# A change to a kernel

A Trainium2 kernel in raw Bass. Each change is traced through the code before it is run; then its result is given, and at the end why.

## The inputs

From the reference program:

~~~python
kernel_name = 'mk_flamingo_gated_d1_seqx_r4_439fe1'
~~~

The reference program's inputs, by name, type and shape:

~~~text
x: float32 [8, 256, 512]
ctx_2048: float32 [8, 256, 512]
g_xattn: float32 [1]
g_ffn: float32 [1]
L0_xattn_Wq: float32 [1024, 512]
L0_xattn_Wk: float32 [512, 128]
L0_xattn_Wv: float32 [512, 128]
L0_xattn_Wsk: float32 [512, 128]
L0_xattn_Wsv: float32 [512, 128]
L0_xattn_Wo: float32 [512, 512]
L0_ffn_w_router: float32 [512, 128]
L0_ffn_w_gate: float32 [512, 2048]
L0_ffn_w_up: float32 [512, 2048]
L0_ffn_w_down: float32 [256, 512]
L0_ffn_amplitudes: float32 [128, 8, 2]
L0_ffn_expert_scale: float32 [128]
L0_ffn_shared_w_gate: float32 [512, 512]
L0_ffn_shared_w_up: float32 [512, 512]
L0_ffn_shared_w_down: float32 [512, 512]
~~~

## The kernel

This version passes the check below. Parts that the changes do not touch are left out, as marked.

~~~python
from contextlib import ExitStack
import numpy as np
import concourse.bass as bass
from concourse import mybir
ALU = mybir.AluOpType
ACT = mybir.ActivationFunctionType
AX = mybir.AxisListType
F32 = mybir.dt.float32
F32R = mybir.dt.float32r
P = 128
B, T, HID = 8, 256, 512
H, HK = 32, 8
G = H // HK
# ... lines 14 to 19 stand in the diff
UNITS = HK * NB
GROUPS = B * HK
LN_EPS = 1e-5
PASSES = (("hi", "hi"), ("lo", "hi"), ("hi", "lo"))
PARTS = len(PASSES)
DATA, FINE, TOP = W, W + PARTS * D, W + PARTS * D + 2
ROWS = TOP + 2
MASKED = -float(2.0 ** 100)
E, TOPK, KB, FI = 128, 4, 8, 256
# ... lines 29 to 31 left out
GT = B * T // NG
TOK = B * T
NS, NE = FS // P, KB * FI // P
SHARED, SDOWN, EXPERT = 1, 1 + NS, 3 + NS
DOWN = EXPERT + NE
HALF = FI // P
TILES = GT // P
PAIRS = NT // 2
# ... lines 40 to 46 stand in the diff
KEEP_K, KEEP_Q = K_PROJ[1] + 2, Q_PROJ[3] + 2
TURN_V, TURN_ROWS, TIMES_WO, TURN_X = 16, (53, 54), (56, 58), (63, 64)
LOAD_X1, X1_ROOTS, X1_NORMALISE, KEEP_X = 42, 59, (62, 63), 67
PAIRED = HK // 2
STACK_K = tuple(4 * g + LAG + 4 - UNITS for g in range(HK))
STACK_Q = tuple(8 * p + LAG + 8 - UNITS for p in range(PAIRED))
DIRECT, FILL_ROWS, SECOND_Q = 2, {0: 3, 2: 4, 4: 5, 6: 6, 8: 7}, (3, 6, 9, 12)
# ... lines 54 to 57 left out
def due(n, offset, first=0):
    b, rest = divmod(n - offset, UNITS)
    return b if rest == 0 and first <= b < B else None
def group_due(n, offset):
    g, rest = divmod(n - offset, NB)
    return g if rest == 0 and 0 <= g < GROUPS else None
# ... lines 64 to 69 left out
def projections():
    order = [("prep", 0, i) for i in range(4)] + [("k", 0, 0)] + [("q", 0, r) for r in range(G)] + [("v", 0, 0)]
    order += [("prep", 1, i) for i in range(4)] + [("k", 1, 0)]
    kinds = [("prep", PREP, 2), ("k", K_PROJ[1:], 2), ("q", Q_PROJ, 1), ("v", V_PROJ[1:], 1), ("turn_v", (TURN_V,), 0),
             ("rows", TURN_ROWS, 0), ("wo", TIMES_WO, 0), ("x", TURN_X, 0)]
    for n in range(SLOTS):
        for kind, offsets, first in kinds:
            for i, offset in enumerate(offsets):
                b = query_turn(n, i) if kind == "q" else due(n, offset, first)
                if b is not None:
                    order.append((kind, b, i))
    return {job: n for n, job in enumerate(order)}
def build(nc, a, out):
    ctx = ExitStack()
    base = -(-nc.sbuf_base // 64) * 64
    KIB = 1024
    def at(name, where, shape, dt=F32):
        return nc.alloc_sbuf_tensor_at(name, shape, dt, offset=base + where)
    def ps(name, shape):
        return ctx.enter_context(nc.psum_tensor(name, shape, F32))
    def sem(name):
        return ctx.enter_context(nc.semaphore(name))
# ... lines 92 to 106 stand in the diff
    OS = at("oT_sums", 196 * KIB, [P, T])
    VA = at("v_ones", 197 * KIB, [P, NB, HK, 2 * D])
    X1 = at("x1_rows", 201 * KIB, [P, TB, HID])
    X1N = at("x1_normal", 208 * KIB, [P, TB, HID])
    NMT = at("max_rows", 212 * KIB, [2 * 2 * NB, 4, P], F32R)
    NMH = at("max_halves", 214 * KIB, [P, 2, 2, 2 * NB], F32R)
    XT = {h: at(f"xnT_{h}", n * 32 * KIB, [P, HC, TOK], F32R) for n, h in enumerate(("hi", "lo"))}
# ... lines 114 to 118 left out
    BS = at("basis", 100 * KIB, [P, 2, GT])
    PR_ = at("probs", 108 * KIB, [P, NT, E + 4])
# ... lines 121 to 125 left out
    WB = {h: at(f"w_{h}", (136 + n * 8) * KIB, [P, 2, 2, 4 * P], F32R) for n, h in enumerate(("hi", "lo"))}
    WD = {h: at(f"w_down_{h}", (152 + n * 8) * KIB, [P, 4, HID], F32R) for n, h in enumerate(("hi", "lo"))}
    X = at("x_rows", 168 * KIB, [P, NT, HID])
    DL = {h: at(f"down_{h}", (208 + n * 4) * KIB, [P, 2, 4, P], F32R) for n, h in enumerate(("hi", "lo"))}
    WR = {h: at(f"w_router_{h}", (216 + n * 2) * KIB, [P, 4 * P], F32R) for n, h in enumerate(("hi", "lo"))}
    small = [0]
    def little(name, shape, dt=F32):
        n = int(np.prod(shape[1:])) * 4
# ... lines 134 to 140 stand in the diff
    top8 = at("top8", 207 * KIB + 320, [P, NT, 8])
    mv, x1_mv = little("mean_var", [P, NT, 2]), little("x1_mean_var", [P, NT, 2])
    ve, rstd, tmp = little("var_eps", [P, NT]), little("rstd", [P, NT]), little("tmp", [P, NT])
    x1_ve, x1_rstd, x1_tmp = little("x1_var_eps", [P, NT]), little("x1_rstd", [P, NT]), little("x1_tmp", [P, NT])
    half = little("minus_half", [P, TB])
    gates, tg = little("gates", [P, 2]), little("tanh_gates", [P, 2])
    RI = little("inv_sums", [P, TB, G])
    amp, amp2, mix = little("amp", [P, KB, 2]), little("amp2", [P, KB]), little("mix", [P, KB])
    escale, mix_sum = little("escale", [P, 1]), little("mix_sum", [P, 1])
    per_tile = {n: little(n, [P, NT]) for n in ("row_max", "row_sum", "row_inv", "top_sum", "top_inv")}
# ... lines 151 to 157 stand in the diff
    ST = ps("ps_scoresT", [P, 2, 2, 4 * W])
    POB = ps("ps_o", [P, 2, T])
    PNM = ps("ps_o_max", [P, 2, T])
    PO, PN, PM = POB[:, 0, :], PNM[:, 0, :], PNM[0:4 * NB, 1, 0:P]
    PG = SA[:, :, :, :].rearrange("p s h n -> p s (h n)")
    PU = ST[:, :, :, :].rearrange("p s h n -> p s (h n)")
    PC = [POB[:, :, :].rearrange("p h n -> p (h n)"), PNM[:, :, :].rearrange("p h n -> p (h n)")]
    ident_in, consts_in, gates_in = sem("ident_in"), sem("consts_in"), sem("gates_in")
    ctx_first, ctx_in, x_in, x1_in = sem("ctx_first"), sem("ctx_in"), sem("x_in"), sem("x1_in")
    stage_in = [sem(f"stage_in{n}") for n in range(16)]
    weights_hi, weights_dve, weights_pool = sem("weights_hi"), sem("weights_dve"), sem("weights_pool")
    ones_set, tg_done, q_rows_set, k_rows_set = sem("ones_set"), sem("tg_done"), sem("q_rows_set"), sem("k_rows_set")
    dve_chain, pool_chain = sem("dve_chain"), sem("pool_chain")
    stats_done, rstd_done, xn_done = sem("stats_done"), sem("rstd_done"), sem("xn_done")
    prep_t, prep_hi = sem("prep_t"), sem("prep_hi")
# ... lines 173 to 179 stand in the diff
    s_mm, max_done, nm_hi, nm_lo, nm_t, nm_out = (
        sem("s_mm"), sem("max_done"), sem("nm_hi"), sem("nm_lo"), sem("nm_t"), sem("nm_out"))
    st_mm, exp_done, pv_mm, oT_out, o_turned, inv_done, o_done = (
        sem("st_mm"), sem("exp_done"), sem("pv_mm"), sem("oT_out"), sem("o_turned"), sem("inv_done"), sem("o_done"))
    oT_mm, oT_hi, wo_mm, x1_st, x1_ag, x1_rt, x1_n = (
        sem("oT_mm"), sem("oT_hi"), sem("wo_mm"), sem("x1_st"), sem("x1_ag"), sem("x1_rt"), sem("x1_n"))
    xT_mm, xT_hi, x1_kept, xT_kept = sem("xT_mm"), sem("xT_hi"), sem("x1_kept"), sem("xT_kept")
    xT_in = [sem(f"xT_in{q}") for q in range(NG - 1)]
    raw_in = [sem("raw_in0"), sem("raw_in1")]
    w_hi, w_lo = sem("w_hi_done"), sem("w_lo_done")
    router_mm, logits_out, logits_t, logits_in = sem("router_mm"), sem("logits_out"), sem("logits_t"), sem("logits_in")
    pads_set, shifted, expo_done, coeff_done, coeff_t, coeff_out = (
        sem("pads_set"), sem("shifted"), sem("expo_done"), sem("coeff_done"), sem("coeff_t"), sem("coeff_out"))
    gate_mm, up_mm, silu_done, prod_done, basis_done, acc_done = (
        sem("gate_mm"), sem("up_mm"), sem("silu_done"), sem("prod_done"), sem("basis_done"), sem("acc_done"))
    mix_done, c_mm, c_out, c_kept = sem("mix_done"), sem("c_mm"), sem("c_out"), sem("c_kept")
    c_in = [sem("c_in0"), sem("c_in1")]
    sd_hi, sd_lo, sd_mm, sd_out, all_in = sem("sd_hi"), sem("sd_lo"), sem("sd_mm"), sem("sd_out"), sem("all_in")
    d_hi, d_lo, d_mm, d_out, stored = sem("d_hi"), sem("d_lo"), sem("d_mm"), sem("d_out"), sem("stored")
# ... lines 199 to 203 left out
    def q_order(part, c):
        return part[:, c, :].rearrange("p (r g d) -> p g r d", r=G, g=HK)
# ... lines 206 to 208 left out
    for c in range(2 * HC):
        if c == HC:
            halves.append(kv_half(1))
        halves.append((wq_d[:, c, :], {h: q_order(WQ[h], c) for h in WQ}, ("g r d", dict(g=HK, r=G))))
# ... lines 213 to 231 left out
    for r in range(G):
        FIRST_BANKS["q", 0, r] = (PG, PU)[r // 2][:, r % 2, :]
    def place(*job):
        return FIRST_BANKS[job] if job in FIRST_BANKS else PJ[:, JOBS[job] % 2, :]
    def passed(*job):
        return JOBS[job] + 1
    def tile_columns(i):
        src, t = i // TB, i % TB
        return slice(None), slice(src * HC, (src + 1) * HC), slice(t * P, (t + 1) * P)
    def group_columns(t):
        return slice(t * GT, (t + 1) * GT)
# ... lines 243 to 251 left out
    def split_places(part, idx):
        if idx == 0:
            return WR[part][:, 0:2 * P], WR[part][:, 2 * P:4 * P]
        if SDOWN <= idx < EXPERT or idx == DOWN:
            c = 2 * (idx - SDOWN) if idx < DOWN else 0
            return WD[part][:, c, :], WD[part][:, c + 1, :]
        return WB[part][:, idx % 2, 0, :], WB[part][:, idx % 2, 1, :]
    def raw_places(idx):
        if idx == 0:
            return raw[:, 0, 0, 0:2 * P], raw[:, 0, 0, 2 * P:4 * P]
        return raw[:, idx % 2, 0, :], raw[:, idx % 2, 1, :]
    def at_tile(view, t):
        return view[:, :, t * P:(t + 1) * P]
    def pair_rows(p):
        return mixed[:, :, p * 2 * P:(p + 1) * 2 * P]
    def pair_part(h, s):
# ... lines 268 to 273 stand in the diff
        sp.dma_start(CTX[:, 0], ctx_t[:, 0, 0]).then_inc(ctx_first, 16)
        sp.dma_start(CTX[:, 1], ctx_t[:, 0, 1]).then_inc(ctx_in, 16)
        def weight(n):
            if n >= 8:
                wait_split(sp, n - 8)
            src = halves[n][0]
            dst = staging(n)
            if len(src.shape) == 3:
                dst = chunks(dst)
            sp.dma_start(dst, src).then_inc(stage_in[n], 16)
        def load_rows(b):
            sp.wait_ge(prep_t, 4 * b)
            sp.dma_start(XN[:], x_t[:, b]).then_inc(x_in, 16)
            sp.dma_start(CTX[:], ctx_t[:, b]).then_inc(ctx_in, 16)
# ... lines 288 to 315 stand in the diff
            sp.wait_ge(q_kept, 16 * PARTS * (b + 1))
            if b == 0:
# ... lines 318 to 324 stand in the diff
                sp.wait_ge(w_lo, (idx - 1) * 2)
            for dst, src in zip(raw_places(idx), (first, second)):
                sp.dma_start(dst.rearrange("p (c n) -> p c n", c=src.shape[1]), src).then_inc(raw_in[idx % 2], 16)
        def load_shared(n):
            load(SHARED + n, cols(a["L0_ffn_shared_w_gate"], n), cols(a["L0_ffn_shared_w_up"], n))
        for n in range(FIRST_O):
            weight(n)
# ... lines 332 to 347 left out
        for n in range(SLOTS):
            if n == TANH - 24:
                for dst, src in ((gates[:, 0:1], a["g_xattn"].partition_broadcast(P)),
# ... lines 351 to 353 left out
                    sp.dma_start(dst, src).then_inc(gates_in, 16)
# ... lines 355 to 360 left out
            for g in range(HK):
# ... lines 362 to 377 left out
            for t in range(TB):
                b = due(n, TIMES_WO[t] + 2)
                if b is not None:
                    sp.wait_ge(pj_done, passed("wo", b, t))
                    sp.dma_start(x1_kept_d[:, b, t], X1[:, t, :]).then_inc(x1_kept, 16)
            b = due(n, KEEP_X)
            if b is not None and b < SPILLED:
                sp.wait_ge(pj_done, passed("x", b, TB - 1))
                for j, h in enumerate(("hi", "lo")):
# ... lines 387 to 389 left out
            if s == 1:
                sp.wait_ge(q_kept, 16 * PARTS * B)
# ... lines 392 to 394 left out
            if s in XT_AT:
                m, j = XT_AT[s]
                sp.wait_ge(pj_done, passed("v", B - 1, 0))
                sp.wait_ge(xT_kept, 32 * (m + 1))
                sp.dma_start(XT[("hi", "lo")[j]][:, :, m * T:(m + 1) * T].bitcast(F32), xT_kept_d[m, j]).then_inc(xT_in[m // 2], 16)
# ... lines 400 to 405 left out
        sp.dma_start(X[:, :, :].rearrange("p (b t) d -> p b t d", t=TB), x1_kept_d).then_inc(all_in, 16)
# ... lines 407 to 431 left out
        for t in range(NT):
            sp.wait_ge(d_out, t + 1)
            sp.dma_start(out_t[:, t], X[:, t, :]).then_inc(stored, 16)
        sp.wait_ge(stored, 16 * NT)
    @block.gpsimd
    def _(pool):
        count = [0]
        def link(ins):
            count[0] += 1
            ins.then_inc(pool_chain, 1)
            pool.wait_ge(pool_chain, count[0])
        def inverse_roots(var, v, r, t, b):
            ts = slice(b * TB, (b + 1) * TB)
# ... lines 445 to 456 left out
        def weights_low(n):
            pool.wait_ge(weights_hi, n + 1)
            pool.tensor_tensor(halves[n][1]["lo"], staged(n), halves[n][1]["hi"].bitcast(F32),
                               ALU.subtract).then_inc(weights_pool, 1)
        def split_lo(idx):
            pool.wait_ge(w_hi, idx * 2 + 2)
            for src, hi, lo in zip(raw_places(idx), split_places("hi", idx), split_places("lo", idx)):
                pool.tensor_tensor(lo, src, hi.bitcast(F32), ALU.subtract).then_inc(w_lo, 1)
# ... lines 465 to 472 left out
        for n in range(SLOTS):
# ... lines 474 to 486 left out
            if n == END + LAG:
                pool.wait_ge(st_mm, END)
                pool.memset(PR_[:, :, E:E + 4], -5.0).then_inc(pads_set, 1)
        def add_up(e):
            for t in range(NG):
# ... lines 492 to 494 left out
                dst = mixed[:, e % HALF, group_columns(t)]
                pool.tensor_tensor(dst, dst, BS[:, t % 2, :], ALU.add).then_inc(acc_done, 1)
        for idx in range(SHARED + 2, EXPERT + HALF + 1):
            split_lo(idx)
        for e in range(HALF, NE):
            split_lo(EXPERT + e + 1)
            add_up(e)
    @block.scalar
    def _(act):
        def weights_high(n):
# ... lines 505 to 517 stand in the diff
        def k_high(b):
# ... lines 519 to 527 stand in the diff
                if b == 1:
# ... lines 529 to 542 stand in the diff
            act.wait_ge(st_mm, n + 1)
            if n == NB:
                wait_split(act, len(halves) - 1)
# ... lines 546 to 552 stand in the diff
            act.wait_ge(pv_mm, n + 1)
            if n >= 1:
                act.wait_ge(o_turned, n)
            act.activation(OS[:], PO, ACT.Copy).then_inc(oT_out, 1)
        def rows_high(b, t):
            act.wait_ge(oT_mm, TB * b + t + 1)
            if t == 0 and 1 <= b <= SPILLED:
                act.wait_ge(xT_kept, 32 * b)
            act.activation(OT["hi"][:, t], chunks(place("rows", b, t)), ACT.Copy).then_inc(oT_hi, 1)
        def x_high(b, t):
            act.wait_ge(xT_mm, TB * b + t + 1)
            act.activation(xT_place("hi", b, t), chunks(place("x", b, t)), ACT.Copy).then_inc(xT_hi, 1)
        def split_hi(idx, used=None):
# ... lines 566 to 568 left out
            for src, dst in zip(raw_places(idx), split_places("hi", idx)):
                act.activation(dst, src, ACT.Copy).then_inc(w_hi, 1)
        def logits_high(q):
            act.wait_ge(router_mm, q + 1)
            act.activation(logitsT[:, q, :], PG[:, q % 2 if q < 3 else 0, :], ACT.Copy).then_inc(logits_out, 1)
        def silu(q):
            act.wait_ge(gate_mm, q + 1)
            if q >= 2:
                act.wait_ge(prod_done, q - 1)
            act.activation(SG[:, q % 2, :], PG[:, q % 2, :], ACT.Silu).then_inc(silu_done, 1)
        act.dma_start(ident[:], a["identity"]).then_inc(ident_in, 16)
        for dst, src in ((key_rows[:], a["key_rows"]), (onehot[:], a["onehot"]), (slopes[:], a["slopes"])):
# ... lines 581 to 586 stand in the diff
        prep_high(0, 3)
        for n in range(7, BY_DVE):
            weights_high(n)
        k_high(0)
        for n in HALF_V:
            weights_high(n)
# ... lines 593 to 595 left out
        for r in range(G):
# ... lines 597 to 606 left out
        for n in range(SLOTS):
# ... lines 608 to 614 left out
            for i in range(G):
# ... lines 616 to 625 left out
            if LAG <= n < END + LAG:
                exponentials(n - LAG)
            m = group_due(n, NM_TURN)
            if m is not None:
                max_out(m)
            m = group_due(n, NM_TURN + 1)
# ... lines 632 to 642 left out
            m = group_due(n, PV_OUT)
# ... lines 644 to 648 left out
            if s == 20:
                act.wait_ge(k_kept, 16 * PARTS * B)
# ... lines 651 to 657 left out
        used = {(n, t): q for q, (n, t) in enumerate(TILES_S)}
# ... lines 659 to 673 left out
        def shared_hi(t):
# ... lines 675 to 677 left out
            act.activation(DL["hi"][:, t % 2], at_tile(hT, t), ACT.Copy).then_inc(sd_hi, 1)
        def coeff_columns(q):
            act.wait_ge(coeff_t, q + 1)
            act.activation(coeffT[:, group_columns(q)], PC[q % 2], ACT.Copy).then_inc(coeff_out, 1)
        def coeff_row(q):
            act.wait_ge(c_mm, q + 1)
            act.activation(cS[:, group_columns(q)], PC[q % 2][0:KB], ACT.Copy).then_inc(c_out, 1)
# ... lines 685 to 692 left out
        def pair_hi(p):
# ... lines 694 to 698 left out
            act.activation(pair_part("hi", p % 2), pair_rows(p), ACT.Copy).then_inc(d_hi, 1)
# ... lines 700 to 713 left out
    def _(dve):
        count = [0]
        def link(ins):
            count[0] += 1
            ins.then_inc(dve_chain, 1)
# ... lines 719 to 724 left out
        def normalise(b, t):
# ... lines 726 to 728 left out
            dve.tensor_scalar(XN[:, t, :], XN[:, t, :], mv[:, n, 0:1], rstd[:, n:n + 1],
                              ALU.subtract, ALU.mult).then_inc(xn_done, 1)
        def weights_low(n):
            dve.wait_ge(weights_hi, n + 1)
            dve.tensor_tensor(halves[n][1]["lo"], staged(n), halves[n][1]["hi"].bitcast(F32),
                              ALU.subtract).then_inc(weights_dve, 1)
        def prep_low(b, i):
            dve.wait_ge(prep_hi, 4 * b + i + 1)
            dve.tensor_tensor(AT["lo"][tile_columns(i)], chunks(place("prep", b, i)),
# ... lines 738 to 756 stand in the diff
                dve.wait_ge(ones_set, 1)
            dve.tensor_copy(VA[:, :, :, 0:D], place("turn_v", b, 0).rearrange(
                "p (j g d) -> p j g d", j=NB, g=HK)).then_inc(pj_done, 1)
        def maxima(n):
            g, i = n // NB, n % NB
# ... lines 762 to 770 stand in the diff
                dve.wait_ge(nm_t, n - 1)
            dve.tensor_copy(NMH[:, n % 2, 0], NM[:, n % 2, :]).then_inc(nm_hi, 1)
            dve.wait_ge(nm_hi, n + 1)
            dve.tensor_tensor(NMH[:, n % 2, 1], NM[:, n % 2, :], NMH[:, n % 2, 0].bitcast(F32),
                              ALU.subtract).then_inc(nm_lo, 1)
        def norm(n):
            b, g = divmod(n, HK)
            dve.wait_ge(o_turned, n + 1)
            v = PN.rearrange("p (t r e) -> p t r e", t=TB, r=G)
            dve.reciprocal(RI[:], v[:, :, :, D]).then_inc(inv_done, 1)
# ... lines 781 to 783 left out
            dve.tensor_tensor(O[:, :, g * G * D:(g + 1) * G * D].rearrange("p t (r d) -> p t r d", r=G),
                              v[:, :, :, 0:D], RI[:].unsqueeze(3).broadcast_to([P, TB, G, D]),
                              ALU.mult).then_inc(o_done, 1)
        def rows_low(b, t):
            dve.wait_ge(oT_hi, TB * b + t + 1)
            dve.tensor_tensor(OT["lo"][:, t], chunks(place("rows", b, t)),
                              OT["hi"][:, t].bitcast(F32), ALU.subtract).then_inc(pj_done, 1)
        def residual(b, t):
# ... lines 792 to 796 left out
            dve.scalar_tensor_tensor(out=X1[:, t, :], in0=place("wo", b, t), scalar=tg[:, 0:1],
                                     in1=X1[:, t, :], op0=ALU.mult, op1=ALU.add).then_inc(pj_done, 1)
            dve.wait_ge(pj_done, passed("wo", b, t))
# ... lines 800 to 802 left out
        def x1_normalise(b, t):
# ... lines 804 to 806 left out
            dve.tensor_scalar(X1N[:, t, :], X1[:, t, :], x1_mv[:, n, 0:1], x1_rstd[:, n:n + 1],
                              ALU.subtract, ALU.mult).then_inc(x1_n, 1)
        def x_low(b, t):
            dve.wait_ge(xT_hi, TB * b + t + 1)
            dve.tensor_tensor(xT_place("lo", b, t), chunks(place("x", b, t)),
                              xT_place("hi", b, t).bitcast(F32), ALU.subtract).then_inc(pj_done, 1)
        def times(q, dst):
            dve.wait_ge(silu_done, q + 1)
            dve.wait_ge(up_mm, q + 1)
            return dve.tensor_tensor(dst, PU[:, q % 2, :], SG[:, q % 2, :], ALU.mult).then_inc(prod_done, 1)
# ... lines 817 to 838 left out
        for r in range(G):
# ... lines 840 to 846 left out
        for n in range(SLOTS):
            m = group_due(n, NORM)
# ... lines 849 to 859 left out
            for i in range(G):
# ... lines 861 to 869 left out
            for t in range(TB):
# ... lines 871 to 873 left out
                b = due(n, TIMES_WO[t] + 1)
                if b is not None:
                    residual(b, t)
                b = due(n, TURN_X[t] + 1)
                if b is not None:
                    x_low(b, t)
# ... lines 880 to 886 stand in the diff
                b = due(n, STATS[t], 2)
                if b is not None:
                    row_stats(b, t)
                b = due(n, NORMALISE[t], 2)
                if b is not None:
                    normalise(b, t)
# ... lines 893 to 895 left out
        def mixture():
# ... lines 897 to 899 left out
            link(dve.tensor_reduce(mix_sum[:], amp2[:], AX.X, ALU.add))
# ... lines 901 to 907 left out
        def over(v):
            return v.unsqueeze(2).broadcast_to([P, NT, E])
        def top_experts(step):
            w = per_tile
            if step == 0:
                dve.wait_ge(logits_in, NG)
                link(dve.tensor_reduce(w["row_max"][:], probs, AX.X, ALU.max))
            elif step == 1:
                dve.tensor_tensor(probs, probs, over(w["row_max"][:]), ALU.subtract).then_inc(shifted, 1)
            elif step == 4:
                dve.wait_ge(expo_done, 1)
                link(dve.tensor_reduce(w["row_sum"][:], probs, AX.X, ALU.add))
# ... lines 920 to 922 left out
            elif step in (6, 7):
                dve.wait_ge(pads_set, 1)
                for t in range((step - 6) * 8, (step - 5) * 8):
                    ins = dve.max(top8[:, t, :], PR_[:, t, 0:E])
                link(ins)
            elif step == 8:
                link(dve.tensor_reduce(w["top_sum"][:], top8[:, :, 0:TOPK], AX.X, ALU.add))
# ... lines 930 to 932 left out
            elif step in (9, 10):
                for t in range((step - 9) * 8, (step - 8) * 8):
                    ins = dve.match_replace(probs_left[:, t, :], top8[:, t, :], PR_[:, t, :], 0.0)
                link(ins)
            elif step == 11:
                link(dve.tensor_tensor(probs, probs, probs_left[:, :, 0:E], ALU.subtract))
# ... lines 939 to 949 left out
        def shared_lo(t):
            dve.wait_ge(sd_hi, t + 1)
            dve.tensor_tensor(DL["lo"][:, t % 2], at_tile(hT, t), DL["hi"][:, t % 2].bitcast(F32),
                              ALU.subtract).then_inc(sd_lo, 1)
        def add_rows(t, src, mm, done):
            dve.wait_ge(mm, t + 1)
            dve.scalar_tensor_tensor(out=X[:, t, :], in0=src, scalar=tg[:, 1:2], in1=X[:, t, :],
# ... lines 957 to 964 left out
        def basis(e, t):
# ... lines 966 to 973 left out
            dst = mixed[:, e, group_columns(t)] if e < HALF else BS[:, t % 2, :]
            dve.tensor_tensor(dst, BS[:, t % 2, :], cB[:, k % 2, group_columns(t)], ALU.mult).then_inc(basis_done, 1)
# ... lines 976 to 978 left out
        def pair_lo(p):
            dve.wait_ge(d_hi, p + 1)
            dve.tensor_tensor(pair_part("lo", p % 2), pair_rows(p), pair_part("hi", p % 2).bitcast(F32),
                              ALU.subtract).then_inc(d_lo, 1)
# ... lines 983 to 998 left out
    def _(pe):
        def product(out, stat, mov, cs, before=None):
            for c in cs:
                if before:
                    before(c)
                for j, (s, m) in enumerate(PASSES):
                    ins = pe.matmul(out, stat(s, c), mov(m, c), start=c == cs[0] and j == 0,
                                    stop=c == cs[-1] and j == PARTS - 1)
            return ins
        def take_bank(*job):
            n = JOBS[job]
            if n >= 2:
                pe.wait_ge(pj_done, n - 1)
            return PJ[:, n % 2, :]
        def prep(b, i):
            dst = take_bank("prep", b, i)
# ... lines 1015 to 1021 left out
            rows = CTX if src == 0 else XN
            for c in range(HC):
                ins = pe.transpose(dst[:, c * P:(c + 1) * P], rows[:, t, c * P:(c + 1) * P], ident[:])
            ins.then_inc(prep_t, 1)
        def keys_values(job, b, src):
            if (job, b) == ("k", 0):
                dst = place(job, b, 0)
                pe.wait_ge(pj_done, passed("prep", b, 2 * src + 1))
            elif src == 0:
                dst = take_bank(job, b, 0)
                pe.wait_ge(pj_done, passed("prep", b, 3))
            else:
                dst = place(job, b, 0)
# ... lines 1035 to 1037 left out
            return product(dst[:, src * T:(src + 1) * T], lambda h, c: WKV[h][:, m + src, c, :],
                           lambda h, c: AT[h][:, src * HC + c, :], range(HC))
        def queries(b, r):
            dst = take_bank("q", b, r)
            product(dst[:, 0:T], lambda h, c: WQ[h][:, c, r * P:(r + 1) * P], lambda h, c: AT[h][:, c, :], range(2 * HC)
                    ).then_inc(q_mm, 1)
        def first_queries(cs):
            for c in cs:
                wait_split(pe, HALF_Q[c])
                for r in range(G):
                    for j, (w, m) in enumerate(PASSES):
                        ins = pe.matmul(place("q", 0, r)[:, 0:T], WQ[w][:, c, r * P:(r + 1) * P], AT[m][:, c, :],
                                        start=c == 0 and j == 0, stop=c == 2 * HC - 1 and j == PARTS - 1)
                    if c == 2 * HC - 1:
                        ins.then_inc(q_mm, 1)
        def turn_v(b):
# ... lines 1054 to 1060 stand in the diff
            g, i = divmod(u, NB)
            if i == 0:
                pe.wait_ge(k_in[g], 16 * (b + 1))
                if b == 0 and g < DIRECT:
                    pe.wait_ge(q_first[g], 16 * PARTS)
                else:
# ... lines 1067 to 1076 stand in the diff
            if n >= 1:
                pe.wait_ge(nm_out, n)
            if n > TURNS_BETWEEN:
                pe.wait_ge(o_done, n - TURNS_BETWEEN)
            pe.transpose(PM, NMH[:, n % 2].rearrange("p h c -> p (h c)").bitcast(F32), ident[:]).then_inc(nm_t, 1)
        def scores_turned(n):
            b, u = divmod(n, UNITS)
            g, j = divmod(u, NB)
            if j == 0:
                pe.wait_ge(max_in[g], 16 * (b + 1))
# ... lines 1087 to 1094 stand in the diff
            pe.wait_ge(pj_done, passed("turn_v", b, 0))
            pe.wait_ge(exp_done, NB * (n + 1))
            if n >= 1:
                pe.wait_ge(oT_out, n)
            for j in range(NB):
# ... lines 1100 to 1106 stand in the diff
            pe.wait_ge(oT_out, n + 1)
            if n >= 1:
                pe.wait_ge(o_done, n)
            pe.wait_ge(nm_out, min(n + TURNS_BETWEEN + 1, GROUPS))
            for t in range(TB):
                ins = pe.transpose(PN[:, t * P:(t + 1) * P], OS[:, t * P:(t + 1) * P], ident[:])
            ins.then_inc(o_turned, 1)
        def turn_rows(b, t):
            dst = take_bank("rows", b, t)
            pe.wait_ge(o_done, HK * (b + 1))
            for c in range(HC):
                ins = pe.transpose(dst[:, c * P:(c + 1) * P], O[:, t, c * P:(c + 1) * P], ident[:])
            ins.then_inc(oT_mm, 1)
        def times_wo(b, t):
            dst = take_bank("wo", b, t)
            pe.wait_ge(pj_done, passed("rows", b, t))
            product(dst, lambda h, c: OT[h][:, t, c, :], lambda h, c: WO[h][:, c, :], range(HC)).then_inc(wo_mm, 1)
        def turn_x(b, t):
            dst = take_bank("x", b, t)
            pe.wait_ge(x1_n, TB * b + t + 1)
            for c in range(HC):
                ins = pe.transpose(dst[:, c * P:(c + 1) * P], X1N[:, t, c * P:(c + 1) * P], ident[:])
            ins.then_inc(xT_mm, 1)
# ... lines 1130 to 1133 left out
        def router(q):
            if q == 0:
                pe.wait_ge(w_lo, 2)
                pe.wait_ge(max_done, END)
# ... lines 1138 to 1141 left out
            else:
                pe.wait_ge(pj_done, passed("x", B - 1, TB - 1))
# ... lines 1144 to 1162 left out
        pe.wait_ge(ident_in, 16)
# ... lines 1164 to 1171 left out
        for src in range(2):
            ins = keys_values("v", 0, src)
        ins.then_inc(v_mm, 1)
        for i in range(4):
            prep(1, i)
        for src in range(2):
            ins = keys_values("k", 1, src)
        ins.then_inc(k_mm, 1)
        for n in range(SLOTS):
            if n < END:
                scores(n)
            if LAG <= n < END + LAG:
                scores_turned(n - LAG)
            m = group_due(n, NM_TURN)
            if m is not None:
                turn_max(m)
            m = group_due(n, PV)
            if m is not None:
                times_v(m)
            m = group_due(n, TURN_O)
# ... lines 1192 to 1197 left out
            for src in range(2):
                b = due(n, K_PROJ[src], 2)
                if b is not None:
                    ins = keys_values("k", b, src)
                    if src == 1:
                        ins.then_inc(k_mm, 1)
            for i in range(G):
# ... lines 1205 to 1207 left out
            for src in range(2):
                b = due(n, V_PROJ[src], 1)
                if b is not None:
                    ins = keys_values("v", b, src)
                    if src == 1:
                        ins.then_inc(v_mm, 1)
# ... lines 1214 to 1235 left out
        def turn_logits(q):
            pe.wait_ge(logits_out, q + 1)
            if q == 0:
                pe.wait_ge(pj_done, len(JOBS))
            if q >= 2:
                pe.wait_ge(logits_in, q - 1)
            for j in range(4):
                ins = pe.transpose(PJ[:, q % 2, j * P:(j + 1) * P], logitsT[:, q, j * P:(j + 1) * P], ident[:])
            ins.then_inc(logits_t, 1)
# ... lines 1245 to 1251 left out
        def coeff_columns(q):
            if q >= 2:
                pe.wait_ge(coeff_out, q - 1)
            for j in range(4):
                ins = pe.transpose(PC[q % 2][:, j * P:(j + 1) * P], PR_[:, q * 4 + j, 0:E], ident[:])
            ins.then_inc(coeff_t, 1)
# ... lines 1258 to 1296 left out
def constants():
    w = np.arange(W)
# ... lines 1299 to 1302 left out
    high = top_bits(slope)
    mid = top_bits(slope - high)
    low = slope - high - mid
    onehot, per_head = np.zeros((P, W), np.float32), np.zeros((P, H), np.float32)
    onehot[:W] = np.eye(W)
    per_head[:W] = high
    onehot[FINE:FINE + 2] = 1.0
# ... lines 1310 to 1323 stand in the diff
    import concourse.bacc as bacc
    from concourse.bass_utils import run_bass_kernel_spmd
    nc = bacc.Bacc("TRN2", target_bir_lowering=False, num_devices=1, dynamic_dma_scratch_size=1024)
    arrays, aps = {}, {}
    for name, v in {**inputs, **constants()}.items():
        v = np.ascontiguousarray(v)
        arrays[f"in_{name}"] = v
        aps[name] = nc.dram_tensor(f"in_{name}", v.shape, mybir.dt.from_np(v.dtype), kind="ExternalInput").ap()
    out = nc.dram_tensor("out", (B, T, HID), F32, kind="ExternalOutput").ap()
    build(nc, aps, out)
    return run_bass_kernel_spmd(nc, [arrays], core_ids=[0]).results[0]["out"]
~~~

## The check

Each version is built for the chip and then run in the instruction-level simulator with its race detector on. The run must end, and the outputs must be finite and agree with the reference within bounds. A version can fail by a data race, a semaphore race, a deadlock, NaN or inf, wrong values, a read of memory that it has not written, or a refusal by the build. The simulator fills memory that was never written with NaN and refuses most reads of bytes that still belong to an earlier tile.

## Change 1, to the kernel above

~~~diff
--- before.py
+++ after.py
@@ -14,6 +14,7 @@
 D = HID // H
 W = 64
 NB = T // W
+HQ = W // 2
 HC = HID // P
 TB = T // P
 NT = B * TB
@@ -40,7 +41,7 @@
 LAST = NE - 1
 SPILLED = B - 2
 LAG = 14
-NM_TURN, PV, PV_OUT, TURN_O, NORM = 5, LAG + 5, LAG + 6, LAG + 9, LAG + 10
+NM_TURN, PV, PV_OUT, TURN_O, NORM = 6, LAG + 5, LAG + 6, LAG + 9, LAG + 10
 TURNS_BETWEEN = (TURN_O - NM_TURN) // NB
 LOAD_ROWS, STATS, NORMALISE = -59, (-48, -47), (-38, -37)
 PREP, K_PROJ, Q_PROJ, V_PROJ = (-32, -31, -30, -29), (-27, -26), (-24, -22, -20, -18), (-4, -3)
@@ -92,15 +93,15 @@
     WQ = {h: at(f"wq_{h}", n * 16 * KIB, [P, 2 * HC, HID], F32R) for n, h in enumerate(("hi", "lo"))}
     WKV = {h: at(f"wkv_{h}", (32 + n * 8) * KIB, [P, 4, HC, P], F32R) for n, h in enumerate(("hi", "lo"))}
     AT = {h: at(f"actT_{h}", (48 + n * 8) * KIB, [P, 2 * HC, T], F32R) for n, h in enumerate(("hi", "lo"))}
-    QS = at("q_stack", 64 * KIB, [P, HK, 2, NB, 2 * W], F32R)
-    KS = at("k_stack", 96 * KIB, [P, HK, 2, NB, 2 * W], F32R)
-    Q = {h: at(f"qT_{h}", (128 + n * 4) * KIB, [P, 2, NB, 2, W], F32R) for n, h in enumerate(("hi", "lo"))}
-    VT = at("vT", 136 * KIB, [P, 2, NB, 2, W])
+    QS = at("q_stack", 64 * KIB, [P, HK, NB, 2, G, HQ], F32R)
+    KS = at("k_stack", 96 * KIB, [P, HK, NB, 2, W, 2], F32R)
+    Q = {h: at(f"qT_{h}", (128 + n * 4) * KIB, [P, NB, 2, G, HQ], F32R) for n, h in enumerate(("hi", "lo"))}
+    VT = at("vT", 136 * KIB, [P, 2, NB, W, 2])
     CTX = at("ctx_rows", 140 * KIB, [P, TB, HID])
     XN = at("xn_rows", 144 * KIB, [P, TB, HID])
-    K = {h: at(f"kT_{h}", (148 + n * 2) * KIB, [P, NB, 2, W], F32R) for n, h in enumerate(("hi", "lo"))}
+    K = {h: at(f"kT_{h}", (148 + n * 2) * KIB, [P, NB, W, 2], F32R) for n, h in enumerate(("hi", "lo"))}
     WO = {h: at(f"wo_{h}", (152 + n * 8) * KIB, [P, HC, HID], F32R) for n, h in enumerate(("hi", "lo"))}
-    PT = at("probsT", 168 * KIB, [P, 2, 2 * NB, G, W])
+    PT = at("probsT", 168 * KIB, [P, 2, 2 * NB, 2, G, HQ])
     stage = at("w_stage", 168 * KIB, [P, 8, HID])
     OT = {h: at(f"oT_{h}", (184 + n * 4) * KIB, [P, TB, HC, P], F32R) for n, h in enumerate(("hi", "lo"))}
     O = at("o_rows", 192 * KIB, [P, TB, HID])
@@ -134,7 +135,7 @@
         small[0] += -(-n // 32) * 32
         return at(name, 220 * KIB + small[0] - -(-n // 32) * 32, shape, dt)
     ident = at("ident", 205 * KIB, [P, P])
-    onehot, slopes = at("onehot", 205 * KIB + 512, [P, W]), at("slopes", 205 * KIB + 768, [P, HK, 2, 2])
+    onehot, slopes = at("onehot", 205 * KIB + 512, [P, W]), at("slopes", 205 * KIB + 768, [P, HK, G])
     key_rows = at("key_rows", 206 * KIB, [P, 2, W])
     stats, x1_stats = at("stats", 206 * KIB + 512, [P, NT, 6]), at("x1_stats", 206 * KIB + 896, [P, NT, 6])
     NM = at("neg_max", 207 * KIB + 256, [P, 2, 2 * NB])
@@ -151,7 +152,8 @@
     x1_kept_d = nc.dram_tensor("x1_kept", (B, T, HID), F32).ap().rearrange("b (t p) d -> p b t d", p=P)
     xT_kept_d = nc.dram_tensor("xT_kept", (SPILLED, 2, P, HC, T), F32).ap()
     q_kept_d = nc.dram_tensor("q_kept", (2, HK, PARTS, D, 2 * NB * 2 * W), F32).ap()
-    k_kept_d = nc.dram_tensor("k_kept", (2, HK, PARTS, D, NB * 2 * W), F32).ap()
+    k_padded_d = nc.dram_tensor("k_kept", (2 * W + 2 * HK * PARTS * D * 2 * T,), F32).ap()
+    k_kept_d = k_padded_d[2 * W:].rearrange("(i g j d n) -> i g j d n", i=2, g=HK, j=PARTS, d=D)
     c_rows = nc.dram_tensor("coeff_rows", (KB, TOK), F32).ap()
     PJ = ps("ps_proj", [P, 2, HID])
     SA = ps("ps_scores", [P, 2, 2, 4 * W])
@@ -173,7 +175,7 @@
     q_mm, k_mm, v_mm, q_hi, k_hi = sem("q_mm"), sem("k_mm"), sem("v_mm"), sem("q_hi"), sem("k_hi")
     pj_done = sem("pj_done")
     v_turned = sem("v_turned")
-    k_kept, q_kept = sem("k_kept"), sem("q_kept")
+    k_kept, q_kept, pad_kept = sem("k_kept"), sem("q_kept"), sem("pad_kept")
     k_in, max_in = ([sem(f"{n}_in{g}") for g in range(HK)] for n in ("k", "max"))
     q_in = [sem(f"q_in{p}") for p in range(PAIRED)]
     q_first = [sem(f"q_first{g}") for g in range(DIRECT)]
@@ -268,6 +270,10 @@
         return DL[h][:, s].rearrange("p (c j) n -> p c (j n)", c=HALF)
     def down_bank(t):
         return PJ[:, t % 2, :] if t // 2 % 2 == 0 else PC[t % 2]
+    def key_pairs(buf, g):
+        row = 2 * T
+        return bass.AP(k_padded_d.tensor, k_padded_d.offset + (buf * HK + g) * PARTS * D * row,
+                       [[row, PARTS * D], [2 * W, NB], [1, 4 * W]])
     block = ctx.enter_context(nc.Block())
     @block.sync
     def _(sp):
@@ -288,28 +294,28 @@
         def keep_k(b):
             sp.wait_ge(pj_done, passed("k", b, 0))
             for j, (_, part) in enumerate(PASSES):
-                sp.dma_start(k_kept_d[b % 2, :, j], K[part][:].rearrange("p j s w -> p (j s w)").bitcast(F32)
+                sp.dma_start(k_kept_d[b % 2, :, j], K[part][:].rearrange("p j w s -> p (j w s)").bitcast(F32)
                              ).then_inc(k_kept, 16)
         def keep_q(b):
             sp.wait_ge(pj_done, passed("q", b, G - 1))
             for j, (part, _) in enumerate(PASSES):
-                sp.dma_start(q_kept_d[b % 2, :, j], Q[part][:].rearrange("p a i r w -> p (a i r w)").bitcast(F32)
+                sp.dma_start(q_kept_d[b % 2, :, j], Q[part][:].rearrange("p i f r w -> p (i f r w)").bitcast(F32)
                              ).then_inc(q_kept, 16)
         def stack_k(b, g):
             sp.wait_ge(k_kept, 16 * PARTS * (b + 1))
             if b == 0:
+                sp.wait_ge(pad_kept, 16)
                 sp.wait_ge(k_rows_set, g + 1)
             else:
                 sp.wait_ge(st_mm, (b - 1) * UNITS + NB * (g + 1))
-            rows = k_kept_d[b % 2, g].rearrange("j d n -> (j d) n")
-            sp.dma_start(KS[DATA:FINE, g].rearrange("p v j n -> p v (j n)").bitcast(F32),
-                         rows.unsqueeze(1).broadcast_to([PARTS * D, 2, NB * 2 * W])).then_inc(k_in[g], 16)
+            sp.dma_start(KS[DATA:FINE, g].rearrange("p i v w s -> p i (v w s)").bitcast(F32),
+                         key_pairs(b % 2, g)).then_inc(k_in[g], 16)
         def stack_q_first(g):
             sp.wait_ge(pj_done, passed("q", 0, G - 1))
             sp.wait_ge(q_rows_set, 4 * (g + 1))
             for j, (part, _) in enumerate(PASSES):
-                sp.dma_start(QS[DATA + j * D:DATA + (j + 1) * D, g].rearrange("p a i n -> p (a i n)").bitcast(F32),
-                             Q[part][g * D:(g + 1) * D].rearrange("p a i r w -> p (a i r w)").bitcast(F32)
+                sp.dma_start(QS[DATA + j * D:DATA + (j + 1) * D, g].rearrange("p i f r w -> p (i f r w)").bitcast(F32),
+                             Q[part][g * D:(g + 1) * D].rearrange("p i f r w -> p (i f r w)").bitcast(F32)
                              ).then_inc(q_first[g], 16)
         def stack_q(b, p):
             gs = slice(2 * p, 2 * p + 2)
@@ -318,7 +324,7 @@
                 sp.wait_ge(q_rows_set, 8 * (p + 1))
             else:
                 sp.wait_ge(st_mm, (b - 1) * UNITS + 2 * NB * (p + 1))
-            sp.dma_start(QS[DATA:FINE, gs].rearrange("p g a i n -> p g (a i n)").bitcast(F32),
+            sp.dma_start(QS[DATA:FINE, gs].rearrange("p g i f r w -> p g (i f r w)").bitcast(F32),
                          q_kept_d[b % 2, gs].rearrange("g j d n -> (j d) g n")).then_inc(q_in[p], 16)
         def load(idx, first, second):
             if idx >= 2:
@@ -505,13 +511,15 @@
             act.wait_ge(stage_in[n], 16)
             act.activation(halves[n][1]["hi"], staged(n), ACT.Copy).then_inc(weights_hi, 1)
         def key_rows_out(g):
-            act.activation(KS[:, g].rearrange("p v j (s w) -> p v (j s) w", s=2),
-                           key_rows[:].unsqueeze(2).broadcast_to([P, 2, NB * 2, W]), ACT.Copy).then_inc(k_rows_set, 1)
+            act.activation(KS[:, g].rearrange("p i v w s -> p i (v w) s"),
+                           key_rows[:].rearrange("p v w -> p (v w)").unsqueeze(1).unsqueeze(3).broadcast_to(
+                               [P, NB, 2 * W, 2]),
+                           ACT.Copy).then_inc(k_rows_set, 1)
         def query_rows_out(g):
-            for c in range(2):
-                for h in range(2):
-                    act.activation(QS[:, g, c, :, h * W:(h + 1) * W], onehot[:].unsqueeze(1).broadcast_to([P, NB, W]),
-                                   ACT.Copy, scale=slopes[:, g, c, h:h + 1]).then_inc(q_rows_set, 1)
+            for r in range(G):
+                act.activation(QS[:, g, :, :, r, :],
+                               onehot[:].rearrange("p (f w) -> p f w", f=2).unsqueeze(1).broadcast_to([P, NB, 2, HQ]),
+                               ACT.Copy, scale=slopes[:, g, r:r + 1]).then_inc(q_rows_set, 1)
         def prep_high(b, i):
             act.wait_ge(prep_t, 4 * b + i + 1)
             act.activation(AT["hi"][tile_columns(i)], chunks(place("prep", b, i)), ACT.Copy).then_inc(prep_hi, 1)
@@ -519,9 +527,8 @@
             act.wait_ge(k_mm, b + 1)
             if b >= 1:
                 act.wait_ge(k_kept, 16 * PARTS * b)
-            act.activation(K["hi"][:].rearrange("p j s w -> p s j w"),
-                           place("k", b, 0).rearrange("p (s j w) -> p s j w", s=2, j=NB),
-                           ACT.Copy).then_inc(k_hi, 1)
+            act.activation(K["hi"][:].rearrange("p j w s -> p s (j w)"),
+                           place("k", b, 0).rearrange("p (s n) -> p s n", s=2), ACT.Copy).then_inc(k_hi, 1)
         def q_high(b, r):
             if b >= 1 and r == 0:
                 act.wait_ge(q_kept, 16 * PARTS * b)
@@ -529,14 +536,14 @@
                     for g in range(DIRECT):
                         act.wait_ge(q_first[g], 16 * PARTS)
             act.wait_ge(q_mm, G * b + r + 1)
-            act.activation(Q["hi"][:, r // 2, :, r % 2, :],
-                           place("q", b, r)[:, 0:T].rearrange("p (i w) -> p i w", i=NB), ACT.Copy).then_inc(q_hi, 1)
+            act.activation(Q["hi"][:, :, :, r, :].rearrange("p i f w -> p (i f) w"),
+                           place("q", b, r)[:, 0:T].rearrange("p (c w) -> p c w", w=HQ), ACT.Copy).then_inc(q_hi, 1)
         def max_out(n):
             act.wait_ge(nm_t, n + 1)
             act.activation(NMT[:, n % 4, :], PM, ACT.Copy).then_inc(nm_out, 1)
         def stack_max(n):
             act.wait_ge(nm_out, n + 1)
-            act.dma_start(QS[TOP:ROWS, n % HK].rearrange("p a i n -> p (a i) n").bitcast(F32),
+            act.dma_start(QS[TOP:ROWS, n % HK].rearrange("p i f r w -> p (i f) (r w)").bitcast(F32),
                           NMT[:, n % 4, :].bitcast(F32)).then_inc(max_in[n % HK], 16)
         def exponentials(n):
             g, j = n // NB, n % NB
@@ -546,7 +553,7 @@
             if j == 0 and g >= 2:
                 act.wait_ge(pv_mm, g - 1)
             blocks = 2 if j < NB - 1 else 1
-            act.activation(PT[:, g % 2, 2 * j:2 * j + blocks].rearrange("p h r w -> p (h r w)"),
+            act.activation(PT[:, g % 2, 2 * j:2 * j + blocks].rearrange("p h f r w -> p (h f r w)"),
                            ST[:, n % 2, 0:blocks].rearrange("p h n -> p (h n)"), ACT.Exp,
                            scale=float(D) ** -0.5).then_inc(exp_done, 1)
         def pv_out(n):
@@ -581,6 +588,8 @@
             act.dma_start(dst, src).then_inc(consts_in, 16)
         prep_high(0, 0)
         prep_high(0, 1)
+        act.wait_ge(ident_in, 16)
+        act.dma_start(k_padded_d[0:2 * W].unsqueeze(0), ident[0:1, :]).then_inc(pad_kept, 16)
         for n in range(7):
             weights_high(n)
         prep_high(0, 2)
@@ -738,19 +747,20 @@
                               AT["hi"][tile_columns(i)].bitcast(F32), ALU.subtract).then_inc(pj_done, 1)
         def k_low(b):
             dve.wait_ge(k_hi, b + 1)
-            dve.tensor_tensor(K["lo"][:].rearrange("p j s w -> p s j w"),
-                              place("k", b, 0).rearrange("p (s j w) -> p s j w", s=2, j=NB),
-                              K["hi"][:].bitcast(F32).rearrange("p j s w -> p s j w"), ALU.subtract
+            dve.tensor_tensor(K["lo"][:].rearrange("p j w s -> p s (j w)"),
+                              place("k", b, 0).rearrange("p (s n) -> p s n", s=2),
+                              K["hi"][:].bitcast(F32).rearrange("p j w s -> p s (j w)"), ALU.subtract
                               ).then_inc(pj_done, 1)
         def q_low(b, r):
             dve.wait_ge(q_hi, G * b + r + 1)
-            dve.tensor_tensor(Q["lo"][:, r // 2, :, r % 2, :],
-                              place("q", b, r)[:, 0:T].rearrange("p (i w) -> p i w", i=NB),
-                              Q["hi"][:, r // 2, :, r % 2, :].bitcast(F32), ALU.subtract).then_inc(pj_done, 1)
+            dve.tensor_tensor(Q["lo"][:, :, :, r, :].rearrange("p i f w -> p (i f) w"),
+                              place("q", b, r)[:, 0:T].rearrange("p (c w) -> p c w", w=HQ),
+                              Q["hi"][:, :, :, r, :].rearrange("p i f w -> p (i f) w").bitcast(F32), ALU.subtract
+                              ).then_inc(pj_done, 1)
         def v_out(b):
             dve.wait_ge(v_mm, b + 1)
-            dve.tensor_copy(VT[:, b % 2].rearrange("p j s w -> p s j w"),
-                            place("v", b, 0).rearrange("p (s j w) -> p s j w", s=2, j=NB)).then_inc(pj_done, 1)
+            dve.tensor_copy(VT[:, b % 2].rearrange("p j w s -> p s (j w)"),
+                            place("v", b, 0).rearrange("p (s n) -> p s n", s=2)).then_inc(pj_done, 1)
         def v_turned_out(b):
             dve.wait_ge(v_turned, b + 1)
             if b == 0:
@@ -762,9 +772,9 @@
             dve.wait_ge(s_mm, n + 1)
             if i == 0 and g >= 2:
                 dve.wait_ge(nm_lo, g - 1)
-            keys = 4 * W if i else 2 * W
-            dve.tensor_reduce(NM[:, g % 2].rearrange("p (a i) -> p a i", a=2)[:, :, i], SA[:, n % 2, :, 0:keys],
-                              AX.X, ALU.max, negate=True).then_inc(max_done, 1)
+            keys = 2 * (W + HQ) if i else 2 * W
+            dve.tensor_reduce(NM[:, g % 2, 2 * i:2 * i + 2], SA[:, n % 2, :, 0:keys], AX.X, ALU.max, negate=True
+                              ).then_inc(max_done, 1)
         def max_halves(n):
             dve.wait_ge(max_done, NB * (n + 1))
             if n >= 2:
@@ -880,7 +890,7 @@
                 b = due(n, X1_NORMALISE[t])
                 if b is not None:
                     x1_normalise(b, t)
-            m = group_due(n, NM_TURN - 1)
+            m = group_due(n, NM_TURN - 2)
             if m is not None:
                 max_halves(m)
             for t in range(TB):
@@ -1054,7 +1064,7 @@
             dst = take_bank("turn_v", b, 0)
             pe.wait_ge(pj_done, passed("v", b, 0))
             for j in range(NB):
-                ins = pe.transpose(dst[:, j * P:(j + 1) * P], VT[:, b % 2, j].rearrange("p s w -> p (s w)"), ident[:])
+                ins = pe.transpose(dst[:, j * P:(j + 1) * P], VT[:, b % 2, j].rearrange("p w s -> p (w s)"), ident[:])
             ins.then_inc(v_turned, 1)
         def scores(n):
             b, u = divmod(n, UNITS)
@@ -1067,10 +1077,12 @@
                     pe.wait_ge(q_in[g // 2], 16 * (b + (g >= DIRECT)))
             if n >= 2:
                 pe.wait_ge(max_done, n - 1)
-            blocks = 2 if i else 1
-            keys = KS[0:TOP, g].rearrange("p v j n -> p (v j) n")[:, i:i + 3 * blocks - 2:3, :]
-            for c in range(2):
-                ins = pe.matmul(SA[:, n % 2, c, 0:blocks * 2 * W], QS[0:TOP, g, c, i, :], keys, start=True, stop=True)
+            keys = KS[0:TOP, g, i].rearrange("p v w s -> p (v w) s")
+            for f in range(2):
+                near = slice(f * HQ, f * HQ + W + HQ) if i else slice(W, 2 * W)
+                ins = pe.matmul(SA[:, n % 2, f, 0:2 * (near.stop - near.start)],
+                                QS[0:TOP, g, i, f].rearrange("p r w -> p (r w)"),
+                                keys[:, near, :].rearrange("p w s -> p (w s)"), start=True, stop=True)
             ins.then_inc(s_mm, 1)
         def turn_max(n):
             pe.wait_ge(nm_lo, n + 1)
@@ -1087,8 +1099,8 @@
             if n >= 2:
                 pe.wait_ge(exp_done, n - 1)
             for v in range(2 if j < NB - 1 else 1):
-                ins = pe.matmul(ST[:, n % 2, v, :], KS[0:ROWS, g, v, j, :], QS[0:ROWS, g, :, j + v, :],
-                                start=True, stop=True)
+                ins = pe.matmul(ST[:, n % 2, v, :], KS[0:ROWS, g, j + v, 1 - v].rearrange("p w s -> p (w s)"),
+                                QS[0:ROWS, g, j + v].rearrange("p f r w -> p (f r w)"), start=True, stop=True)
             ins.then_inc(st_mm, 1)
         def times_v(n):
             b, g = divmod(n, HK)
@@ -1100,7 +1112,7 @@
                 cols_j = min(2 * W, T - j * W)
                 for r in range(G):
                     ins = pe.matmul(PO[32 * r:32 * r + 2 * D, j * W:j * W + cols_j], VA[:, j, g, :],
-                                    PT[:, n % 2, 2 * j:2 * j + cols_j // W, r, :],
+                                    PT[:, n % 2, 2 * j:2 * j + cols_j // W, :, r, :].rearrange("p h f w -> p (h f) w"),
                                     start=j == 0, stop=j == NB - 1, skip_group_check=True)
             ins.then_inc(pv_mm, 1)
         def turn_o(n):
@@ -1310,14 +1322,15 @@
     per_head[FINE], per_head[FINE + 1] = mid, low
     keys = np.zeros((P, 2, W), np.float32)
     for v in range(2):
-        rel = w[None, :] - W * v - w[:, None]
+        back = W * (1 - v)
+        rel = w[None, :] - back - w[:, None]
         keys[:W, v] = np.where((rel <= 0) & (rel > -W), rel, MASKED)
-        keys[FINE:FINE + 2, v] = w - W * v
+        keys[FINE:FINE + 2, v] = w - back
         keys[TOP:TOP + 2, v] = 1.0
     return {
         "identity": np.eye(P, dtype=np.float32),
         "onehot": onehot,
-        "slopes": per_head.reshape(P, HK, 2, 2),
+        "slopes": per_head.reshape(P, HK, G),
         "key_rows": keys,
     }
 def kernel(**inputs):
~~~

### Trace

1. Hunks in order.
 - `HQ = W // 2` = 32.
 - `NM_TURN` 5→6.
 - New shapes for `QS`, `KS`, `Q`, `VT`, `K`, `PT`.
 - `slopes` becomes [P, HK, G].
 - `k_padded_d` is a flat DRAM tensor with 128 leading elements; `k_kept_d` is a view of it.
 - New semaphore `pad_kept`; new helper `key_pairs`.
 - `keep_k`, `keep_q`, `stack_k`, `stack_q*` get new views; `stack_k` adds a `pad_kept` wait.
 - ScalarE: constant rows, `k_high`, `q_high`, `stack_max`, the `exponentials` view, and a pad DMA.
 - VectorE: `k_low`, `q_low`, `v_out`, `maxima`, and `max_halves` at `NM_TURN - 2`.
 - TensorE: `turn_v`, `scores`, `scores_turned`, `times_v`.
 - `constants()`: the meaning of v is swapped.

2. Space. `QS` per group is 4·2·4·32 = 1024 words and `KS` is 4·2·64·2 = 1024. Over 8 groups each takes 32 KiB, as before. `Q` stays at 4 KiB, `K` at 2 KiB, `VT` at 4 KiB and `PT` at 16 KiB. `slopes` holds 32 words either way. Nothing in SBUF moves.

3. Does `key_pairs` read the right blocks and stay in bounds? Rows of `k_kept_d` begin at element 128, and each holds 512 words, block j at 128j. `key_pairs` starts 128 words earlier, with `[2 * W, NB], [1, 4 * W]`. So i=2 covers blocks 1 and 2, as v=0 (previous) and v=1 (current). The last read is buf 1, g 7, row 47, i 3: 767·512 + 384 + 256 = 393344. The tensor has 128 + 2·8·48·512 = 393344 words, so the end is exact. The destination `p i (v w s)` is [48, 4, 256], the same shape as the source.

4. For i=0 the v=0 half comes from the preceding row's last block. Who writes it? For buf 0, g 0, row 0 it is the pad, written by `act.dma_start(k_padded_d[0:2 * W].unsqueeze(0), ident[0:1, :])` after `ident_in`. `sp.wait_ge(pad_kept, 16)` precedes the first read. For g ≥ 1 it lies in the same buffer, covered by `k_kept, 16 * PARTS * (b + 1)`.
 For odd b, g=0 it is the end of buffer 0, written by `keep_k(b - 1)` and covered by the same total. Every such word is initialised and finite.

5. That last case adds a new overlap: can `keep_k(b + 1)` overwrite buffer 0 while `stack_k(b, 0)` still reads it? `STACK_K[0]` = -14, so for b=1 the load belongs to slot 18; `KEEP_K` = -24 puts `keep_k(2)` at slot 40. Queue order does not settle completion; the Trainium skill says two DMAs through one engine are not ordered.
 The semaphore chain does. `keep_k(2)` waits for `passed("k", 2, 0)`, which follows `k_low(2)`, `k_hi` and `k_mm`. Those projection matmuls run at slots 37 and 38. TensorE had already passed `pe.wait_ge(k_in[g], 16 * (b + 1))` for b=1, g=0 in slot 32. The read has therefore landed. For b=0 the prologue projection of b=1 writes buffer 1 only, which `stack_k(0, g)` never reads.

6. `scores`. In the 128-key pair, query q = 32f+w needs indices q+1 to q+64. For f=0 that is 1..95, and `near` is 0..95; for f=1 it is 33..127, and `near` is 32..127. For i=0, `near` is 64..127, so the borrowed block is never used.
 The matmul has 192 or 128 columns, within the 256 of `SA[:, n % 2, f]`. `maxima` reads 2·96 = 192 or 128, exactly what was written. Both halves share a bank, but each is one complete start/stop matmul. The second clears bits and no data, as the Trainium skill's PSUM page says.

7. Maximum layout. `NM[:, g % 2, 2 * i:2 * i + 2]` orders columns as (i f), with partitions (r w). After the transpose, `NMT` row h·8+2i+f holds 128 values in (r w) order. `stack_max` writes `p (i f) (r w)` = [2, 8, 128], so the layouts agree.

8. `scores_turned` and values. For key block j: v=0 reads `KS[.., j, 1]` with `QS[.., j]`; v=1 reads `KS[.., j+1, 0]`, which is block j, with query block j+1. For j=3 only v=0 runs. Output partitions are (w s).
 `VT` is transposed as (w s), so the rows of `VA` match. `PT` receives (f r w). `times_v` takes [h, f, w] at fixed r; strides 256 and 128 merge, giving 4·32 = 128 columns, or 2·32 = 64 for j=3. These are in query order.

9. Constant rows. With `back = W * (1 - v)`, v=1 gives k−q and v=0 gives k−64−q, matching the new v. `FINE` rows use k−back; the missing query term is constant over a query's keys, so softmax cancels it. `per_head.reshape(P, HK, G)` gives head g·4+r, which is the old 2c+h. `q_rows_set` still gets four increments per group.

10. Operand legality. `query_rows_out` has three free dims [4, 2, 32]; `key_rows_out` has [4, 128, 2]. `k_high` writes `p s (j w)`, where j stride 128 and w stride 2 merge. `q_high` merges i and f at stride 128 into [8, 32], matching PSUM's `(c w)` with c=8. All PSUM reads are 4-byte, and each VectorE operation takes one PSUM input.

11. `NM_TURN` = 6. `TURNS_BETWEEN` = (23−6)//4 = 4, unchanged, and `max_halves` stays at slot 4m+4. `PM` and `PN` share one bank, so can they meet? `turn_max(n)` at 4n+6 waits for `o_done` n−4, which includes `norm(n−5)` at 4n+4. `turn_o(n−4)` at 4n+7 waits for `nm_out` n+1, from `max_out(n)` at 4n+6. Each wait looks to an earlier slot, or to an earlier producer, so no cycle forms and the bank has one user at a time.

12. `NMT` reuse: `max_out(n)` overwrites the slot read by `stack_max(n−4)`. `scores_turned` for that group waits for `max_in` at slot 4n−2, and ScalarE waits for `st_mm` there before reaching 4n+6. `max_in` needed at 4n+14 is issued at about 4n+7. The call lines lie in an omitted part; the printed `NM_TURN + 1` test agrees.

13. `KS` reuse for b ≥ 1 still waits for `st_mm` through the group's fourth turned score. TensorE's in-order completion also covers the earlier `scores` reads. `stack_q` keeps its waits.

14. Weighing. The riskiest new access is the borrowed block across DRAM buffers. It is closed by the `k_in[0]` wait on TensorE ahead of the next key projection, and by `pad_kept` for the first row. Layouts, masks and counts agree. The remaining doubt is the builder's acceptance of the hand-made access pattern and the omitted call sites. The forecast is a pass.

Verdict before the run: it passes the check (chance of passing: 88 in 100).

### Result

The version passed the check. It also gave the right result on a Trainium2 chip.

## Why change 1 passed

A near version produced NaN or inf:

~~~text
NonfiniteError: k_kept has 128 nan elements, 0.26041666666666663%
~~~

From that version to this one:

~~~diff
--- before.py
+++ after.py
@@ -176,5 +176,5 @@
     pj_done = sem("pj_done")
     v_turned = sem("v_turned")
-    k_kept, q_kept = sem("k_kept"), sem("q_kept")
+    k_kept, q_kept, pad_kept = sem("k_kept"), sem("q_kept"), sem("pad_kept")
     k_in, max_in = ([sem(f"{n}_in{g}") for g in range(HK)] for n in ("k", "max"))
     q_in = [sem(f"q_in{p}") for p in range(PAIRED)]
@@ -305,4 +305,5 @@
             sp.wait_ge(k_kept, 16 * PARTS * (b + 1))
             if b == 0:
+                sp.wait_ge(pad_kept, 16)
                 sp.wait_ge(k_rows_set, g + 1)
             else:
@@ -588,4 +589,6 @@
         prep_high(0, 0)
         prep_high(0, 1)
+        act.wait_ge(ident_in, 16)
+        act.dma_start(k_padded_d[0:2 * W].unsqueeze(0), ident[0:1, :]).then_inc(pad_kept, 16)
         for n in range(7):
             weights_high(n)
~~~

The easiest break was the new backward reach in `key_pairs`: each row read starts 128 words early, so the first row of buffer 0 reads `k_padded_d[0:2 * W]`, which no `keep_k` writes. `act.dma_start(k_padded_d[0:2 * W].unsqueeze(0), ident[0:1, :])` fills those words after `ident_in`, and `sp.wait_ge(pad_kept, 16)` holds the first stack until they have landed. Later batches stay behind it on the same queue.

The near version lacks exactly the semaphore, the wait, that write and the `ident_in` wait before it. Its message counts 128 NaN elements, 0.2604%, so 49152 elements were checked. That is one read: 48 rows of 4 × 256 words. 128 is the pad's size. Likely it was the `b` = 0, `g` = 0 stack. The rule, that never-written memory holds NaN, comes from the check's text; the message shows a DMA source is tested.

The pad's values are not used. `scores` takes `slice(W, 2 * W)` at `i` = 0, and `scores_turned` reads `KS[0:ROWS, g, j + v, 1 - v]`, which never reaches index 0, 0. So the near version would likely be harmless on a chip (not run).

Batches alternate buffers. The borrowed end of buffer 0 is protected by TensorE's `pe.wait_ge(k_in[g], 16 * (b + 1))` before the next key projection.

The trace in hindsight. Step 4 decided it: it named the pad as the only words without a `keep_k` writer and quoted both the write and the `pad_kept` wait, lines the near version lacks. Step 3's bound recounts to 393344 on both sides. Step 5's slots 18, 32 and 40 also recount, and its chain closes the overwrite risk. Step 6 saw that `scores` leaves the borrowed block unused at `i` = 0. Step 12 rested partly on left-out lines for the place of `stack_max`. The result settles the doubt whether the builder accepts the hand-made access pattern, and the chip run agrees with the layouts.

To carry over. When a DMA's access pattern is widened to start before its data, find the writer of the extra words for the first row and a wait on that writer, even if no instruction uses their values later.
